# Rotation of the PSUM job banks by one, the last projection moved into the sums bank, and the waits at the start of the score loop rearranged

A Trainium2 kernel in raw Bass, reviewed for correctness before it was run.

## The reference

~~~python
import numpy as np
import jax
import jax.numpy as jnp
def _softmax(x, axis=-1):
    return jax.nn.softmax(x, axis=axis)
def _gelu(x):
    return jax.nn.gelu(x, approximate=True)
def _silu(x):
    return jax.nn.silu(x)
def _sigmoid(x):
    return jax.nn.sigmoid(x)
def _layernorm(x, axis=-1, eps=1e-05):
    m = jnp.mean(x, axis=axis, keepdims=True)
    v = jnp.var(x, axis=axis, keepdims=True)
    return (x - m) / jnp.sqrt(v + eps)
def _scatter_add(tgt, idx, src, axis=0):
    return tgt.at[idx].add(src)
def _segment_sum(src, seg, n):
    return jax.ops.segment_sum(src, seg, n)
kernel_name = 'mk_adj_resnorm_d2_adj_r2_73db6b'
def setup_inputs(seed: int=0):
    np.random.seed(seed)
    _w = jnp.asarray
    def _rec_inputs():
        import jax
        import jax.numpy as jnp
        _gk = jax.random.key(seed)
        x = 7.22e-05 + 1 * jax.random.normal(jax.random.fold_in(_gk, 1), (8, 1024, 256), jnp.float32)
        _w = (1.0 + jnp.arange(1024, dtype=jnp.float32)) ** (-0.5)
        _w = _w / _w.mean()
        _pij = jnp.clip(0.015625 * _w[:, None] * _w[None, :], 0.0, 1.0)
        _a = jax.random.uniform(jax.random.fold_in(_gk, 2), (1024, 1024)) < _pij
        _af = _a.astype(jnp.float32)
        adj = _af
        return (x, adj)
    x, adj = _rec_inputs()
    def _L0_gnn_setup():
        import jax, jax.numpy as jnp
        import numpy as np
        B, N, D = (8, 1024, 256)
        key = jax.random.key(seed)
        k1, k2, k3, k4, k5 = jax.random.split(key, 5)
        neuron_states = jax.random.normal(k1, (B, N, D), dtype=jnp.float32)
        adjacency = jax.random.randint(k2, (N, N), 0, 2).astype(jnp.float32)
        scale = 1.0 / np.sqrt(D)
        Wq = jax.random.normal(k3, (D, D), dtype=jnp.float32) * scale
        Wk = jax.random.normal(k4, (D, D), dtype=jnp.float32) * scale
        Wv = jax.random.normal(k5, (D, D), dtype=jnp.float32) * scale
        return {'neuron_states': neuron_states, 'adjacency': adjacency, 'Wq': Wq, 'Wk': Wk, 'Wv': Wv}
    _L0_gnn_all = _L0_gnn_setup()
    _L0_gnn_in = {k: v for k, v in _L0_gnn_all.items() if k in ('Wq', 'Wk', 'Wv')}
    del _L0_gnn_all
    def _L1_gnn_setup():
        import jax, jax.numpy as jnp
        import numpy as np
        B, N, D, H = (4, 1024, 256, 8)
        HD = D // H
        key = jax.random.key(seed)
        ks = jax.random.split(key, 10)
        x = jax.random.normal(ks[0], (B, N, D), dtype=jnp.float32)
        adj = (jax.random.uniform(ks[1], (N, N)) < 0.1).astype(jnp.float32)
        s = 1.0 / np.sqrt(D)
        Wq = jax.random.normal(ks[2], (D, D), dtype=jnp.float32) * s
        Wk = jax.random.normal(ks[3], (D, D), dtype=jnp.float32) * s
        Wv = jax.random.normal(ks[4], (D, D), dtype=jnp.float32) * s
        Wo = jax.random.normal(ks[5], (D, D), dtype=jnp.float32) * s
        bq = jnp.zeros((D,), jnp.float32)
        bk = jnp.zeros((D,), jnp.float32)
        bv = jnp.zeros((D,), jnp.float32)
        bo = jnp.zeros((D,), jnp.float32)
        return {'x': x, 'adj': adj, 'Wq': Wq, 'bq': bq, 'Wk': Wk, 'bk': bk, 'Wv': Wv, 'bv': bv, 'Wo': Wo, 'bo': bo}
    _L1_gnn_all = _L1_gnn_setup()
    _L1_gnn_in = {k: v for k, v in _L1_gnn_all.items() if k in ('Wq', 'bq', 'Wk', 'bk', 'Wv', 'bv', 'Wo', 'bo')}
    del _L1_gnn_all
    return {'x': x, 'adj': adj, 'L0_gnn_Wq': _L0_gnn_in['Wq'], 'L0_gnn_Wk': _L0_gnn_in['Wk'], 'L0_gnn_Wv': _L0_gnn_in['Wv'], 'L1_gnn_Wq': _L1_gnn_in['Wq'], 'L1_gnn_bq': _L1_gnn_in['bq'], 'L1_gnn_Wk': _L1_gnn_in['Wk'], 'L1_gnn_bk': _L1_gnn_in['bk'], 'L1_gnn_Wv': _L1_gnn_in['Wv'], 'L1_gnn_bv': _L1_gnn_in['bv'], 'L1_gnn_Wo': _L1_gnn_in['Wo'], 'L1_gnn_bo': _L1_gnn_in['bo']}
def reference(x, adj, L0_gnn_Wq, L0_gnn_Wk, L0_gnn_Wv, L1_gnn_Wq, L1_gnn_bq, L1_gnn_Wk, L1_gnn_bk, L1_gnn_Wv, L1_gnn_bv, L1_gnn_Wo, L1_gnn_bo):
    import jax
    import jax.numpy as jnp
    def _L0_gnn_ref(neuron_states, adjacency, Wq, Wk, Wv):
        import jax, jax.numpy as jnp
        import numpy as np
        B, N, D = (8, 1024, 256)
        q = jnp.einsum('bnd,ed->bne', neuron_states, Wq)
        k = jnp.einsum('bnd,ed->bne', neuron_states, Wk)
        v = jnp.einsum('bnd,ed->bne', neuron_states, Wv)
        rel = jnp.einsum('bnd,bmd->bnm', q, k)
        rel = adjacency.T[None, :, :] * rel
        rel = rel / jnp.linalg.norm(rel, axis=2, keepdims=True)
        return jnp.einsum('bnm,bmd->bnd', rel, v)
    def _L1_gnn_ref(x, adj, Wq, bq, Wk, bk, Wv, bv, Wo, bo):
        import jax, jax.numpy as jnp
        import numpy as np
        B, N, D, H = (4, 1024, 256, 8)
        HD = D // H
        b, n, d = x.shape
        q = (x @ Wq + bq).reshape(b, n, H, HD)
        k = (x @ Wk + bk).reshape(b, n, H, HD)
        v = (x @ Wv + bv).reshape(b, n, H, HD)
        scores = jnp.einsum('bqhd,bkhd->bhqk', q, k) / jnp.sqrt(jnp.float32(HD))
        scores = scores + (1.0 - adj)[None, None, :, :] * -1000000000.0
        attn = jax.nn.softmax(scores, axis=-1)
        out = jnp.einsum('bhqk,bkhd->bqhd', attn, v).reshape(b, n, d)
        return out @ Wo + bo
    x = _layernorm(x + _L0_gnn_ref(x, adj, L0_gnn_Wq, L0_gnn_Wk, L0_gnn_Wv), axis=-1)
    x = _layernorm(x + _L1_gnn_ref(x, adj, L1_gnn_Wq, L1_gnn_bq, L1_gnn_Wk, L1_gnn_bk, L1_gnn_Wv, L1_gnn_bv, L1_gnn_Wo, L1_gnn_bo), axis=-1)
    return x
_drawn_inputs = setup_inputs
def setup_inputs(seed=0):
    import zlib
    import numpy as np
    out = dict(_drawn_inputs(seed))
    spreads = {'L1_gnn_bq': (0.0, 0.1),
     'L1_gnn_bk': (0.0, 0.1),
     'L1_gnn_bv': (0.0, 0.1),
     'L1_gnn_bo': (0.0, 0.1)}
    factors = {}
    for name, (base, spread) in spreads.items():
        noise = np.random.default_rng([zlib.crc32(name.encode()), seed]).standard_normal(out[name].shape)
        drawn = base * np.exp(spread * noise) if base else spread * noise
        out[name] = jnp.asarray(drawn.astype(out[name].dtype))
    for name, factor in factors.items():
        out[name] = (out[name] * factor).astype(out[name].dtype)
    return out
~~~

## The kernel before

This version passed the check below.

Parts that the change does not touch are left out, as marked.

~~~python
from contextlib import ExitStack
import numpy as np
import concourse.bass as bass
from concourse import mybir
ALU = mybir.AluOpType
ACT = mybir.ActivationFunctionType
F32 = mybir.dt.float32
F32R = mybir.dt.float32r
B, N, D, H = 8, 1024, 256, 8
HD = D // H
P = 128
C = D // P
T = N // P
HALF = 512
TH = HALF // P
HPG = P // HD
HG = H // HPG
GQ = 256
QT = GQ // P
UPG = QT * HPG
GROUPS = HG * (N // GQ)
UNITS = GROUPS * UPG
MASK = 1.0e9
EPS = 1e-5
QSCALE = -1.0 / float(np.sqrt(np.float32(HD)))
RING = 6
SUMS, COLS = 6, 7
WO_BANK = (COLS, COLS, 1, SUMS)
TURN_AT = 6
PARTS = 3
NRING = 3
ADJ = 4
def job_list():
    jobs = [("xT", c, q) for q in range(2) for c in range(C)]
    jobs += [("G", 0, m) for m in range(C)]
    jobs += [("v0", p) for p in range(T // 2)]
    jobs += [("rel", 0, m) for m in range(T)]
    jobs += [("G", 1, m) for m in range(C)]
    jobs += [("out", 0, t) for t in range(TH)]
    jobs += [("rel", 1, m) for m in range(TURN_AT)]
    jobs += [("x1T", 0, c) for c in range(C)]
    jobs += [("rel", 1, m) for m in range(TURN_AT, T)]
    jobs += [("qk", 0, 0), ("qk", 0, 1)]
    jobs += [("out", 1, t) for t in range(TH)]
    jobs += [("qk", 0, 2), ("v1", 0, 0)]
    jobs += [("x1T", 1, c) for c in range(C)]
    jobs += [("v1", 0, 1)]
    jobs += [("qk", 1, 0), ("qk", 1, 1), ("v1", 1, 0), ("v1", 1, 1)]
    jobs += [("qk", 1, 2), ("qk", 0, 3), ("qk", 1, 3)]
    return jobs
JOBS = job_list()
CUT = [name for name in JOBS if name[0] not in ("out", "v1")]
INDEX = {name: i for i, name in enumerate(JOBS)}
FIRST_BANK = (4 - (len(JOBS) - 2)) % RING
def bank(name):
    return (INDEX[name] + FIRST_BANK) % RING
def done(name):
    return INDEX[name] + 1
def cut_high(name):
    return CUT.index(name) + 1
def act_copies_second(u):
    g, r = divmod(u, UPG)
    return r == 3 or (g >= 6 and r == 2)
def out_bank(g):
    return SUMS if g < GROUPS - 1 else 0
def unit(u):
    g, r = divmod(u, UPG)
    hg, qp = divmod(g, N // GQ)
    qi, j = divmod(r, HPG)
    return g, hg, qp * GQ, qi, j
def build(nc, x, adj, wq0, wk0, wv0, wq1, bq1, wk1, bk1, wv1, bv1, wo1, bo1, out):
    with ExitStack() as ctx:
        def sb(name, shape, dt=F32):
            return ctx.enter_context(nc.sbuf_tensor(name, shape, dt))
        def sem(name):
            return ctx.enter_context(nc.semaphore(name))
        PS = ctx.enter_context(nc.psum_tensor("PS", [P, 8, HALF], F32))
        def overlay(size, *sets):
            found = []
            for one in sets:
                with ExitStack() as place:
                    for name, shape, dt in one:
                        found.append(place.enter_context(nc.sbuf_tensor(name, shape, dt)))
            sb(sets[0][0][0] + "_place", [P, size])
            return found
        negmask = sb("negmask", [P, T, N])
        A0 = sb("A0", [P, 2, C, D], F32R)
        wv0T = sb("wv0T", [P, 2, C, D], F32R)
        w1 = sb("w1", [P, 3, 2, C, D], F32R)
        wo = sb("wo", [P, C, D])
        bqc = sb("bqc", [P, C])
        bkc = sb("bkc", [P, C])
        bvb = sb("bvb", [P, D])
        bob = sb("bob", [P, D])
        ident = sb("ident", [P, P])
        ones = sb("ones", [P, HD])
        pick = sb("pick", [P, 1])
        mhalf = sb("mhalf", [P, T])
        minus = sb("minus", [P, T])
        eps = sb("eps", [P, T])
        xs, x1Tal = overlay(T * D, [("xs", [P, T, D], F32)], [("x1Tal", [P, C, HALF], F32R)])
        x1 = sb("x1", [P, T, D])
        qhi = QO = sb("QO", [P, HG, N])
        qlo = sb("qlo", [P, HG, N])
        k0 = sb("k0", [P, 2, N])
        QS = sb("QS", [P, 2, HPG, GQ])
        KS0 = sb("KS0", [P, HPG, N])
# ... lines 108 to 196 left out
        K_LOADS = (32 * PARTS, 32 * HPG)
        Q_LOADS = 16 * PARTS
# ... lines 199 to 206 left out
        def load_k(sp, hg, cols, inc):
            for j in range(HPG):
                for r in range(HPG if hg else PARTS):
                    sp.dma_start((KS1 if hg else KS0)[r * HD:(r + 1) * HD, j, cols],
                                 (k1 if hg else k0)[j * HD:(j + 1) * HD, r % 2, cols]).then_inc(ks_in[hg][j], inc)
        def load_q(sp, g):
            _, hg, q0, _, _ = unit(g * UPG)
# ... lines 214 to 224 left out
        def _(sp):
# ... lines 226 to 242 left out
            with sp.Fori(0, B) as b:
                for i in range(ADJ, 2 * T):
                    h0, m0 = divmod(i - ADJ, T)
                    sp.wait_ge(drained, 1 + b * len(JOBS) + done(("rel", h0, m0)))
                    load_adj(sp, i)
                first, second = slice(0, HALF), slice(HALF, N)
                sp.wait_ge(drained, 1 + b * len(JOBS) + done(("qk", 0, 0)))
                load_k(sp, 0, first, 16)
                sp.wait_ge(drained, 1 + b * len(JOBS) + done(("qk", 0, 1)))
                load_first_q(sp)
                sp.wait_ge(drained, 1 + b * len(JOBS) + done(("qk", 1, 0)))
                load_k(sp, 0, second, 16)
                sp.wait_ge(drained, 1 + b * len(JOBS) + done(("qk", 1, 2)))
                load_k(sp, 1, slice(0, N), 32)
                sp.wait_ge(drained, 1 + (b + 1) * len(JOBS))
                load_x(sp, (b + 1) % B)
                for g in range(2, GROUPS):
                    sp.wait_ge(scores, 1 + b * UNITS + (g - 1) * UPG)
                    load_q(sp, g)
# ... lines 262 to 270 left out
        def inverse_deviation(pool, b, k, tiles, steps):
            pool.wait_ge(var_ready, b * 4 + k + 1)
            pool.tensor_tensor(rstd[:, tiles], mv[:, tiles, 1], eps[:, tiles], ALU.add).then_inc(pool_step, 1)
            pool.wait_ge(pool_step, steps + 1)
            return pool.tensor_tensor(rstd[:, tiles], rstd[:, tiles], mhalf[:, tiles], ALU.pow)
        @block.gpsimd
        def _(pool):
# ... lines 278 to 291 left out
            with pool.Fori(0, B) as b:
                for h in range(2):
                    tiles = slice(h * TH, (h + 1) * TH)
                    pool.wait_ge(nsq_ready, b * 2 + h + 1)
                    pool.tensor_tensor(rnorm[:, tiles], nsq[:, tiles], mhalf[:, tiles], ALU.pow) \
                        .then_inc(rnorm_ready, 1)
                    for k, part in enumerate((tiles,) if h == 0 else (slice(TH, T - 1), slice(T - 1, T))):
                        inverse_deviation(pool, b, h + k, part, first + b * per + h + k).then_inc(rstd_ready, 1)
                    if h == 0:
                        alone(pool, rstd_ready, b * 3 + 1)
                        for t in range(2):
                            pool.tensor_scalar(x1[:, t], x1[:, t], mv[:, t, 0:1], rstd[:, t:t + 1],
                                               ALU.subtract, ALU.mult).then_inc(x1_ready, 1)
                pool.wait_ge(wo_in, 16 * 3)
                for h in range(2):
                    for t in range(h * TH, (h + 1) * TH):
                        if t == h * TH:
                            pool.wait_ge(bank_filled, b * len(JOBS) + done(("x1T", h, C - 1)))
                        pool.tensor_tensor(x1[:, t], x1[:, t], bob[:], ALU.add).then_inc(x1b_ready, 1)
                for g in range(GROUPS):
                    pool.wait_ge(probs, b * UNITS + (g + 1) * UPG)
                    pool.tensor_tensor(rrow[:], rowsum[:, g * UPG:(g + 1) * UPG], minus[:], ALU.pow) \
                        .then_inc(rrow_ready, 1)
                    alone(pool, rT_filled, 1 + b * GROUPS + g)
                    alone(pool, rrow_ready, b * GROUPS + g + 1)
                    pool.tensor_copy(rexp, rrow[:].rearrange("p (q j a) -> p q j a", q=QT, a=1)
                                     .to_broadcast([P, QT, HPG, HD])).then_inc(rexp_ready, 1)
                steps = first + b * per + 3
                inverse_deviation(pool, b, 3, slice(0, T), steps).then_inc(pool_step, 1)
                pool.wait_ge(pool_step, steps + 2)
                pool.tensor_tensor(shift[:], mv[:, :, 0], rstd[:], ALU.mult).then_inc(pool_step, 1)
                pool.wait_ge(pool_step, steps + 3)
                pool.tensor_tensor(shift[:], shift[:], minus[:], ALU.mult).then_inc(pool_step, 1)
                alone(pool, pool_step, steps + 4)
                for t in range(T):
                    pool.tensor_scalar(x1[:, t], x1[:, t], rstd[:, t:t + 1], shift[:, t:t + 1],
                                       ALU.mult, ALU.add).then_inc(y_ready, 1)
        @block.tensor
        def _(pe):
            mm = nc.tensor.matmul
            for s in (pv_done, scores, rT_filled):
                pe.sem_inc(s, 1)
            def wait_drained(b, name):
                pe.wait_ge(drained, 1 + b * len(JOBS) + done(name))
            def start_job(b, name):
                i = INDEX[name]
                if i >= RING:
                    wait_drained(b, JOBS[i - RING])
                return PS[:, bank(name)]
            def three_passes(to, stationary, moving, first, final):
                for n, (r, k) in enumerate(((0, 0), (0, 1), (1, 0))):
                    last = mm(to, stationary(r), moving(k), start=first and n == 0, stop=final and n == 2)
                return last
            pe.wait_ge(consts, 6)
            pe.wait_ge(w0_in, 16 * 3)
            for m in range(C):
                for c in range(C):
                    mm(PS[:, m, 0:D], w0[:, 0, c, m * P:(m + 1) * P], w0[:, 1, c, :],
                       start=(c == 0), stop=(c == C - 1)).then_inc(setup_pe, 1)
                    nc.tensor.transpose(PS[:, 2 + m, c * P:(c + 1) * P], w0[:, 2, c, m * P:(m + 1) * P],
                                        ident[:]).then_inc(setup_pe, 1)
            pe.wait_ge(setup_dve, 2 * C)
            with pe.Fori(0, B) as b:
                pe.wait_ge(x_in, b * 16 + 16)
                for q in range(2):
                    for c in range(C):
                        to = start_job(b, ("xT", c, q))
                        for i in range(TH):
                            last = nc.tensor.transpose(to[:, i * P:(i + 1) * P],
                                                       xs[:, q * TH + i, c * P:(c + 1) * P], ident[:])
                        last.then_inc(bank_filled, 1)
                def project_g(h):
                    cols = slice(h * HALF, (h + 1) * HALF)
                    to = [start_job(b, ("G", h, m)) for m in range(C)]
                    for k in range(2):
                        if h == 0 and k == 1:
                            wait_drained(b, ("xT", C - 1, 0))
                        for m in range(C):
                            for c in range(C):
                                for r in range(2 - k):
                                    last = mm(to[m], A0[:, r, c, m * P:(m + 1) * P], xT[:, k, c, cols],
                                              start=(k == c == r == 0), stop=(k == 1 and c == C - 1))
                            if k == 1:
                                last.then_inc(bank_filled, 1)
                pe.wait_ge(high, b * len(CUT) + cut_high(("xT", C - 1, 0)))
                pe.wait_ge(wo_drained, 1 + b * (T // 2))
                project_g(0)
                wait_drained(b, ("xT", C - 1, 1))
                for p in range(T // 2):
# ... lines 381 to 388 left out
                def add_squares(h, m):
                    pe.wait_ge(squared, b * 2 * T + h * T + m + 1)
                    g = m % 4
                    mm(PS[g * HD:(g + 1) * HD, SUMS], ones[:], sq[:, m % 2],
                       start=(m < 4), stop=(m >= 4)).then_inc(sums_added, 1)
                def rel_tiles(h, tiles):
# ... lines 395 to 420 left out
                def turn_x1(h):
                    pe.wait_ge(x1_ready, 1 + b * T + (h + 1) * TH)
                    for c in range(C):
                        to = start_job(b, ("x1T", h, c))
                        for i in range(TH):
                            last = nc.tensor.transpose(to[:, i * P:(i + 1) * P],
                                                       x1[:, h * TH + i, c * P:(c + 1) * P], ident[:])
                        last.then_inc(bank_filled, 1)
                def project_qk(h, parts):
                    for w in parts:
                        hg, q = divmod(w, 2)
                        to = start_job(b, ("qk", h, w))
                        for k in range(2):
                            if w == 0:
                                if k:
                                    wait_drained(b, ("x1T", h, C - 1))
                                else:
                                    pe.wait_ge(high, b * len(CUT) + cut_high(("x1T", h, C - 1)))
                            for c in range(C):
                                for r in range(2 - k):
                                    last = mm(to, w1[:, 0 if q else 1, r, c, hg * P:(hg + 1) * P],
                                              x1T[h][k][:, c, :], start=(k == c == r == 0),
                                              stop=(k == 1 and c == C - 1))
                        last.then_inc(bank_filled, 1)
                def values(h, pairs):
                    for p in pairs:
                        to = start_job(b, ("v1", h, p))
                        for i in range(2):
                            t = 2 * p + i
                            for c in range(C):
                                last = three_passes(to[:, i * D:(i + 1) * D],
                                                    lambda r: x1T[h][r][:, c, t * P:(t + 1) * P],
                                                    lambda k: w1[:, 2, k, c, :], c == 0, c == C - 1)
                        last.then_inc(bank_filled, 1)
                rel_tiles(0, range(T))
                project_g(1)
                add_squares(0, T - 2)
                add_squares(0, T - 1)
                wait_drained(b, ("v0", T // 2 - 1))
                out_tiles(0)
                rel_tiles(1, range(TURN_AT))
                turn_x1(0)
                rel_tiles(1, range(TURN_AT, T))
                pe.wait_ge(w1_high, 3)
                pe.wait_ge(w1_low, 3)
                project_qk(0, (0,))
                add_squares(1, T - 2)
                add_squares(1, T - 1)
                project_qk(0, (1,))
                out_tiles(1)
                project_qk(0, (2,))
                values(0, (0,))
                turn_x1(1)
                values(0, (1,))
                project_qk(1, (0, 1))
                values(1, (0, 1))
                project_qk(1, (2,))
                project_qk(0, (3,))
                def score(u):
                    g, hg, q0, qi, j = unit(u)
                    if u >= 2:
                        pe.wait_ge(masked, b * UNITS + u - 1)
                    if qi == 0 and g % 2 == 0:
                        pe.wait_ge(qs_in[0][j], (b * (GROUPS // 2) + g // 2 + 1) * Q_LOADS)
                    if qi == 0 and g % 2 == 1 and g > 1:
                        pe.wait_ge(qs_in[1][j], (b * (GROUPS // 2 - 1) + g // 2) * Q_LOADS)
                    if qi == 0 and q0 == 0:
                        pe.wait_ge(ks_in[hg][j], (b + 1) * K_LOADS[hg])
                    for h in range(2):
                        last = mm(PS[:, 2 * (u % 2) + h], QS[:, g % 2, j, qi * P:(qi + 1) * P].bitcast(F32R),
                                  (KS1 if hg else KS0)[:, j, h * HALF:(h + 1) * HALF].bitcast(F32R),
                                  start=True, stop=True)
                    last.then_inc(scores, 1)
                def turn(u):
                    pe.wait_ge(probs, b * UNITS + u + 1)
                    for k, (free, done) in enumerate(((pt_a, turned_a), (pt_b, turned_b))):
                        pe.wait_ge(free, 1 + b * UNITS + u)
                        for i in range(TH):
                            t = k * TH + i
                            last = nc.tensor.transpose(PS[:, 4 + k, i * P:(i + 1) * P],
                                                       nr[:, u % NRING, t * P:(t + 1) * P], ident[:])
                        last.then_inc(done, 1)
                def outputs(g, t):
                    hg = unit(g * UPG)[1]
                    if t == 0:
                        pe.wait_ge(pt_a, 1 + b * UNITS + (g + 1) * UPG)
                        pe.wait_ge(pt_b, 1 + b * UNITS + (g + 1) * UPG)
                        if g < GROUPS - 1:
                            pe.wait_ge(o_ready, 1 + b * GROUPS + g)
                    for j in range(HPG):
                        h = hg * HPG + j
                        last = mm(PS[j * HD:(j + 1) * HD, out_bank(g), 0:GQ], vs[:, t, h * HD:(h + 1) * HD],
                                  pt[:, g % 2, j, t, :], start=(t == 0), stop=(t == T - 1))
                    if t == T - 1:
                        last.then_inc(pv_done, 1)
                def turn_rowsums(g):
                    pe.wait_ge(rexp_ready, b * GROUPS + g + 1)
                    pe.wait_ge(rT_ready, 1 + b * GROUPS + g)
                    for qi in range(QT):
                        last = nc.tensor.transpose(PS[:, COLS, qi * P:(qi + 1) * P],
                                                   rexp[:, qi].rearrange("p j d -> p (j d)"), ident[:])
                    last.then_inc(rT_filled, 1)
                def project_out(p):
                    if p == 0:
                        pe.wait_ge(wo_in, 16 * 3)
                    pe.wait_ge(o_ready, 1 + b * GROUPS + GROUPS // 2 + p + 1)
                    for i in range(2):
                        t = 2 * p + i
                        for c in range(C):
                            last = mm(PS[:, WO_BANK[p], i * D:(i + 1) * D], QO[:, c, t * P:(t + 1) * P],
                                      wo[:, c, :], start=(c == 0), stop=(c == C - 1))
                    last.then_inc(wo_filled, 1)
                pe.wait_ge(stacks_ready, 2)
                wait_drained(b, ("qk", 1, 1))
                wait_drained(b, ("v1", 1, 0))
                score(0)
                wait_drained(b, ("v1", 1, 1))
                wait_drained(b, ("qk", 1, 2))
                score(1)
                project_qk(1, (3,))
                wait_drained(b, ("qk", 1, 3))
                for u in range(UNITS):
                    g, r = divmod(u, UPG)
                    if u + 2 < UNITS:
                        score(u + 2)
                    if g >= 6 and r == 1:
                        project_out(g - 6)
                    turn(u)
                    if g >= 1:
                        if r == 4:
                            if g >= 6:
                                pe.wait_ge(wo_drained, 1 + b * (T // 2) + g - 5)
                            turn_rowsums(g - 1)
                        outputs(g - 1, r)
                for t in range(T):
                    if t == TH:
                        pe.wait_ge(wo_drained, 1 + b * (T // 2) + 2)
                        turn_rowsums(GROUPS - 1)
                    outputs(GROUPS - 1, t)
                project_out(2)
                project_out(3)
        @block.scalar
        def _(act):
            for s in (pt_a, rT_ready):
                act.sem_inc(s, 1)
            act.wait_ge(setup_pe, 2 * C * C)
            for m in range(C):
                act.activation(A0[:, 0, m, :], PS[:, m, 0:D], ACT.Copy).then_inc(setup_high, 1)
                act.activation(wv0T[:, 0, m, :], PS[:, 2 + m, 0:D], ACT.Copy).then_inc(setup_high, 1)
            act.wait_ge(w1_in, 16 * (3 + 2 * C))
            act.wait_ge(q_scaled, 2)
            for w in range(3):
                act.activation(w1[:, w, 0], w1in[:, w], ACT.Copy).then_inc(w1_high, 1)
            with act.Fori(0, B) as b:
                def fill_wait(name):
                    act.wait_ge(bank_filled, b * len(JOBS) + done(name))
                    return PS[:, bank(name)]
                def high_half(dst, name):
                    act.activation(dst, fill_wait(name), ACT.Copy).then_inc(high, 1)
                for q in range(2):
                    for c in range(C):
                        high_half(xT[:, 0, c, q * HALF:(q + 1) * HALF], ("xT", c, q))
                for m in range(C):
# ... lines 584 to 586 left out
                def rel_high(h, tiles):
                    for m in tiles:
                        i = h * T + m
                        act.wait_ge(drained, 1 + b * len(JOBS) + done(("rel", h, m)))
                        act.activation(rel[:, 0, m, :], rf[:, i % 2], ACT.Copy).then_inc(high, 1)
                        if i >= 2:
                            act.wait_ge(sums_added, b * 2 * T + i - 1)
                        act.activation(sq[:, i % 2], rf[:, i % 2], ACT.Square).then_inc(squared, 1)
                def move_sums(h):
                    act.wait_ge(sums_added, b * 2 * T + (h + 1) * T)
                    if h:
                        act.wait_ge(cols_ready, b * 2 + h)
                    act.activation(sums, PS[:, SUMS], ACT.Copy).then_inc(sums_out, 1)
                def high_x1T(h):
                    for c in range(C):
                        high_half(x1T[h][0][:, c, :], ("x1T", h, c))
                def high_qk(h, parts):
                    for w in parts:
                        hg, q = divmod(w, 2)
                        dst = qhi[:, hg] if q else (k1 if hg else k0)[:, 0]
                        act.activation(dst[:, h * HALF:(h + 1) * HALF].bitcast(F32R), fill_wait(("qk", h, w)),
                                       ACT.Identity, bias=(bqc if q else bkc)[:, hg:hg + 1]).then_inc(high, 1)
                rel_high(0, range(T))
                for m in range(C):
# ... lines 611 to 626 left out
                def rowsums_out(g):
                    act.wait_ge(rT_filled, 1 + b * GROUPS + g + 1)
                    act.wait_ge(o_ready, 1 + b * GROUPS + g)
                    act.activation(rT, PS[:, COLS, 0:GQ], ACT.Copy).then_inc(rT_ready, 1)
                exps(0)
                high_qk(1, (3,))
                exps(1)
                for u in range(UNITS):
                    g, r = divmod(u, UPG)
                    _, _, _, qi, j = unit(u)
                    if u == UPG + HPG - 1:
                        for head in range(HPG):
                            act.wait_ge(ks_in[1][head], (b + 1) * K_LOADS[1])
                    if r == 0 and g >= 2:
                        act.wait_ge(pv_done, 1 + b * GROUPS + g - 1)
                    act.wait_ge(turned_a, b * UNITS + u + 1)
                    act.activation(pt[:, g % 2, j, 0:TH, qi * P:(qi + 1) * P],
# ... lines 644 to 648 left out
                    if u + 2 < UNITS:
                        exps(u + 2)
                    if g >= 1 and r == 6:
                        rowsums_out(g - 1)
                rowsums_out(GROUPS - 1)
        @block.vector
        def _(dve):
# ... lines 656 to 680 left out
            with dve.Fori(0, B) as b:
                def fill_wait(name):
                    dve.wait_ge(bank_filled, b * len(JOBS) + done(name))
                    return PS[:, bank(name)]
                def low_half(dst, hi, name):
                    dve.wait_ge(high, b * len(CUT) + cut_high(name))
                    v.tensor_tensor(dst, PS[:, bank(name)], hi.bitcast(F32), ALU.subtract) \
                        .then_inc(drained, 1)
# ... lines 689 to 700 left out
                def mask_rel(h):
                    def cut_rel(m):
                        i = h * T + m
                        dve.wait_ge(high, b * len(CUT) + cut_high(("rel", h, m)))
                        v.tensor_tensor(rel[:, 1, m, :], rf[:, i % 2], rel[:, 0, m, :].bitcast(F32),
                                        ALU.subtract).then_inc(rel_cut, 1)
                    for m in range(T):
# ... lines 708 to 712 left out
                        v.tensor_tensor(rf[:, i % 2], fill_wait(("rel", h, m)), adjr[:, i % ADJ], ALU.mult) \
                            .then_inc(drained, 1)
                        if m >= 1 and not (h == 1 and m == TURN_AT):
                            cut_rel(m - 1)
                        if h == 1 and m in (2, 3):
                            normalise([m])
                        if h == 1 and m == TURN_AT - 1:
                            cut_rel(m)
                            low_x1T(0)
# ... lines 722 to 725 left out
                def residual(h):
# ... lines 727 to 729 left out
                    for i in range(TH):
                        t = h * TH + i
                        v.scalar_tensor_tensor(out=x1[:, t], in0=fill_wait(("out", h, i))[:, 0:D],
                                               scalar=rnorm[:, t:t + 1], in1=xs[:, t], op0=ALU.mult,
                                               op1=ALU.add).then_inc(drained, 1)
                        dve.wait_ge(drained, 1 + b * len(JOBS) + done(("out", h, i)))
                        v.bn_stats(stats[:, t], x1[:, t]).then_inc(stat_step, 1)
                        if i == TH - 1 or (h == 1 and i == TH - 2):
                            alone(dve, stat_step, b * 2 * T + t + 1)
                            for n in range(h * TH, t + 1) if h == 0 or i < TH - 1 else (t,):
                                last = v.bn_aggr(mv[:, n], stats[:, n])
                            last.then_inc(var_ready, 1)
                        if h == 1 and i == TH - 2:
                            normalise(range(TH, T - 1))
                def normalise(tiles):
                    dve.wait_ge(rstd_ready, b * 3 + (0, 1, 2)[(tiles[0] >= TH) + (tiles[0] == T - 1)] + 1)
                    for t in tiles:
                        v.tensor_scalar(x1[:, t], x1[:, t], mv[:, t, 0:1], rstd[:, t:t + 1],
                                        ALU.subtract, ALU.mult).then_inc(x1_ready, 1)
                def cut(h, parts):
                    for w in parts:
                        hg, q = divmod(w, 2)
                        cols = slice(h * HALF, (h + 1) * HALF)
                        kh = (k1 if hg else k0)
                        hi, lo = (qhi[:, hg], qlo[:, hg]) if q else (kh[:, 0], kh[:, 1])
                        dve.wait_ge(high, b * len(CUT) + cut_high(("qk", h, w)))
                        v.scalar_tensor_tensor(out=lo[:, cols].bitcast(F32R), in0=PS[:, bank(("qk", h, w))],
                                               scalar=(bqc if q else bkc)[:, hg:hg + 1], in1=hi[:, cols],
                                               op0=ALU.add, op1=ALU.subtract).then_inc(drained, 1)
                def add_bv(h, pairs):
                    if h == 0 and pairs[0] == 0:
                        dve.wait_ge(wo_in, 16 * 3)
                    for p in pairs:
                        t = h * TH + 2 * p
                        src = fill_wait(("v1", h, p)).rearrange("p (t d) -> p t d", d=D)
                        v.tensor_tensor(vs[:, t:t + 2, :], src, bvb[:].rearrange("p (a d) -> p a d", a=1)
                                        .to_broadcast([P, 2, D]), ALU.add).then_inc(drained, 1)
# ... lines 767 to 769 left out
                norm_out(0)
                residual(0)
                mask_rel(1)
                cut(0, (0, 1))
                norm_out(1)
                residual(1)
                normalise([T - 1])
                cut(0, (2,))
                add_bv(0, (0,))
                low_x1T(1)
                add_bv(0, (1,))
                cut(1, (0, 1))
                add_bv(1, (0, 1))
                def mask_scores(u):
                    _, _, q0, qi, _ = unit(u)
                    if u >= NRING:
                        dve.wait_ge(turned_b, b * UNITS + u - NRING + 1)
                    alone(dve, scores, 1 + b * UNITS + u + 1)
                    k = 2 * (u % 2)
                    v.tensor_tensor_reduce(out=nr[:, u % NRING], in0=PS[:, k:k + 2].rearrange("p k n -> p (k n)"),
                                           in1=negmask[:, q0 // P + qi], scale=1.0, scalar=3.0e38,
                                           op0=ALU.add, op1=ALU.min,
                                           accum_out=least[:, u:u + 1]).then_inc(masked, 1)
                def group_out(g):
                    _, hg, q0, _, _ = unit(g * UPG)
                    dve.wait_ge(pv_done, 1 + b * GROUPS + g + 1)
                    dve.wait_ge(rT_ready, 1 + b * GROUPS + g + 1)
                    v.tensor_tensor(QO[:, hg, q0:q0 + GQ], PS[:, out_bank(g), 0:GQ], rT, ALU.mult) \
                        .then_inc(o_ready, 1)
                def residual_out(p):
                    if p == 0:
                        dve.wait_ge(x1b_ready, (b + 1) * T)
                    dve.wait_ge(wo_filled, b * (T // 2) + p + 1)
                    dst = x1[:, 2 * p:2 * p + 2, :].rearrange("p t d -> p (t d)")
                    v.tensor_tensor(dst, PS[:, WO_BANK[p]], dst, ALU.add).then_inc(wo_drained, 1)
                def residual_stats(p, i):
                    dve.wait_ge(wo_drained, 1 + b * (T // 2) + p + 1)
                    v.bn_stats(stats[:, 2 * p + i], x1[:, 2 * p + i]).then_inc(stat_step, 1)
                cut(1, (2,))
                mask_scores(0)
                cut(0, (3,))
                mask_scores(1)
                cut(1, (3,))
                for u in range(UNITS):
                    g, r = divmod(u, UPG)
                    _, _, _, qi, j = unit(u)
                    if r == 0 and g >= 2:
                        group_out(g - 2)
                    if u + 2 < UNITS:
                        mask_scores(u + 2)
                    if u == 2 * UPG - 1:
                        for head in range(HPG):
                            dve.wait_ge(ks_in[1][head], (b + 1) * K_LOADS[1])
                    if not act_copies_second(u):
                        dve.wait_ge(turned_b, b * UNITS + u + 1)
                        v.tensor_copy(pt[:, g % 2, j, TH:T, qi * P:(qi + 1) * P],
                                      PS[:, 5].rearrange("p (t q) -> p t q", q=P)).then_inc(pt_b, 1)
                    if g >= 6 and r == 2:
                        residual_out(g - 6)
                    if g >= 6 and r in (4, 5):
                        residual_stats(g - 6, r - 4)
                group_out(GROUPS - 2)
                group_out(GROUPS - 1)
                for p in (2, 3):
                    residual_out(p)
                    for i in range(2):
                        residual_stats(p, i)
                    alone(dve, stat_step, b * 2 * T + T + 2 * p + 2)
                    for t in range(T - 2) if p == 2 else (T - 2, T - 1):
                        last = v.bn_aggr(mv[:, t], stats[:, t])
                last.then_inc(var_ready, 1)
_INS = ["x", "adj", "L0_gnn_Wq", "L0_gnn_Wk", "L0_gnn_Wv", "L1_gnn_Wq", "L1_gnn_bq", "L1_gnn_Wk", "L1_gnn_bk",
        "L1_gnn_Wv", "L1_gnn_bv", "L1_gnn_Wo", "L1_gnn_bo"]
def kernel(**inputs):
    import concourse.bacc as bacc
    from concourse.bass_utils import run_bass_kernel_spmd
    nc = bacc.Bacc("TRN2", target_bir_lowering=False, num_devices=1, dynamic_dma_scratch_size=2048)
    arrays, args = {}, []
    for name in _INS:
        a = np.ascontiguousarray(inputs[name])
        arrays[f"in_{name}"] = a
        args.append(nc.dram_tensor(f"in_{name}", a.shape, mybir.dt.from_np(a.dtype), kind="ExternalInput").ap())
    out = nc.dram_tensor("out_0", (B, N, D), F32, kind="ExternalOutput").ap()
    build(nc, *args, out)
    r = run_bass_kernel_spmd(nc, [arrays], core_ids=[0])
    return r.results[0]["out_0"]
~~~

## The change

The change lets attention scores start earlier after the projections. The job ring is shifted so that its last six jobs end in banks 0 to 5 in the order in which scores and transposes need them. The final projection `("qk", 1, 3)` goes to the idle `SUMS` bank, so its drain on the Vector engine can slip behind the first unit of the score loop. The waits before `score(0)`, `score(1)` and the first `turn` are cut to match. The last group's output moves to bank 2, and the two first-half projections are issued together to keep the tensor engine busy.

~~~diff
--- before.py
+++ after.py
@@ -50,20 +50,21 @@
     return jobs
 JOBS = job_list()
 CUT = [name for name in JOBS if name[0] not in ("out", "v1")]
 INDEX = {name: i for i, name in enumerate(JOBS)}
-FIRST_BANK = (4 - (len(JOBS) - 2)) % RING
+LATE = ("qk", 1, 3)
+FIRST_BANK = (5 - (len(JOBS) - 2)) % RING
 def bank(name):
-    return (INDEX[name] + FIRST_BANK) % RING
+    return SUMS if name == LATE else (INDEX[name] + FIRST_BANK) % RING
 def done(name):
     return INDEX[name] + 1
 def cut_high(name):
     return CUT.index(name) + 1
 def act_copies_second(u):
     g, r = divmod(u, UPG)
     return r == 3 or (g >= 6 and r == 2)
 def out_bank(g):
-    return SUMS if g < GROUPS - 1 else 0
+    return SUMS if g < GROUPS - 1 else 2
 def unit(u):
     g, r = divmod(u, UPG)
     hg, qp = divmod(g, N // GQ)
     qi, j = divmod(r, HPG)
@@ -334,9 +335,9 @@
             def wait_drained(b, name):
                 pe.wait_ge(drained, 1 + b * len(JOBS) + done(name))
             def start_job(b, name):
                 i = INDEX[name]
-                if i >= RING:
+                if i >= RING and name != LATE:
                     wait_drained(b, JOBS[i - RING])
                 return PS[:, bank(name)]
             def three_passes(to, stationary, moving, first, final):
                 for n, (r, k) in enumerate(((0, 0), (0, 1), (1, 0))):
@@ -462,12 +463,11 @@
                 turn_x1(0)
                 rel_tiles(1, range(TURN_AT, T))
                 pe.wait_ge(w1_high, 3)
                 pe.wait_ge(w1_low, 3)
-                project_qk(0, (0,))
+                project_qk(0, (0, 1))
                 add_squares(1, T - 2)
                 add_squares(1, T - 1)
-                project_qk(0, (1,))
                 out_tiles(1)
                 project_qk(0, (2,))
                 values(0, (0,))
                 turn_x1(1)
@@ -530,16 +530,14 @@
                             last = mm(PS[:, WO_BANK[p], i * D:(i + 1) * D], QO[:, c, t * P:(t + 1) * P],
                                       wo[:, c, :], start=(c == 0), stop=(c == C - 1))
                     last.then_inc(wo_filled, 1)
                 pe.wait_ge(stacks_ready, 2)
-                wait_drained(b, ("qk", 1, 1))
-                wait_drained(b, ("v1", 1, 0))
+                wait_drained(b, ("qk", 1, 0))
                 score(0)
                 wait_drained(b, ("v1", 1, 1))
-                wait_drained(b, ("qk", 1, 2))
                 score(1)
                 project_qk(1, (3,))
-                wait_drained(b, ("qk", 1, 3))
+                wait_drained(b, ("qk", 0, 3))
                 for u in range(UNITS):
                     g, r = divmod(u, UPG)
                     if u + 2 < UNITS:
                         score(u + 2)
@@ -808,9 +806,8 @@
                 cut(1, (2,))
                 mask_scores(0)
                 cut(0, (3,))
                 mask_scores(1)
-                cut(1, (3,))
                 for u in range(UNITS):
                     g, r = divmod(u, UPG)
                     _, _, _, qi, j = unit(u)
                     if r == 0 and g >= 2:
@@ -823,8 +820,10 @@
                     if not act_copies_second(u):
                         dve.wait_ge(turned_b, b * UNITS + u + 1)
                         v.tensor_copy(pt[:, g % 2, j, TH:T, qi * P:(qi + 1) * P],
                                       PS[:, 5].rearrange("p (t q) -> p t q", q=P)).then_inc(pt_b, 1)
+                    if u == 0:
+                        cut(1, (3,))
                     if g >= 6 and r == 2:
                         residual_out(g - 6)
                     if g >= 6 and r in (4, 5):
                         residual_stats(g - 6, r - 4)
~~~

## The check

The check is the build for the chip, then a run in the instruction-level simulator with its race detector on. The run must end, and the outputs must be finite and agree with the reference within bounds. The ways it can end:

A. it passes
B. a data race: two accesses to the same memory (SBUF, PSUM or DRAM) that nothing orders, a PSUM bank conflict among them
C. a semaphore race: a wait that different increments can meet, or an increment or clear that is not ordered with a wait and can change what the wait sees
D. deadlock or hang: instructions wait on each other for ever, whether the build finds the cycle, the simulator stops, or the run times out
E. NaN or inf turns up in an output or on the way
F. wrong values: finite, but they differ from the reference by more than the check allows
G. a read of memory that was never written or still holds another tile's data, or an access out of bounds
H. the build refuses the kernel: no space, an operand or instruction that the hardware rules do not allow, or a check of the builder such as low-precision accumulation
I. the chip stops the program with an error

## The review, before the run

**Bank map.** `job_list()` gives 52 jobs. The tail is `("v1",0,1)`=44, `("qk",1,0)`=45, `("qk",1,1)`=46, `("v1",1,0)`=47, `("v1",1,1)`=48, `("qk",1,2)`=49, `("qk",0,3)`=50, `("qk",1,3)`=51. `FIRST_BANK` is (5-50)%6 = 3, formerly 2. Jobs 45 to 50 therefore sit in banks 0, 1, 2, 3, 4, 5, and job 51 in bank 6.

**Start of the scores (least trust).** `score(u)` writes `PS[:, 2 * (u % 2) + h]` for both h.
- `score(1)` writes banks 2 and 3 (jobs 47, 48). The wait on `("v1", 1, 1)` covers both.
- `turn` writes banks 4 and 5 (jobs 49, 50). The wait on `("qk", 0, 3)` covers both.
- `score(0)` writes banks 0 and 1 (jobs 45, 46). The only drain wait is `wait_drained(b, ("qk", 1, 0))`, that is `drained >= 1 + 52b + 46`. The drain of job 46 is the increment that brings the count to 1 + 52b + 47.

Bank 1 still holds `("qk",1,1)`. ACT reads it in `high_qk`, and the Vector engine reads it in the second step of `cut(1, (0, 1))`.

Other edges that might order these reads before the write:
- `start_job` for jobs 49 and 50 waits for jobs 43 and 44 only.
- `project_qk` waits on `high` only for w == 0.
- `ks_in[0][0]` needs the second-half `load_k`, which SP issues after `done(("qk", 1, 0))`, again 46.
- `qs_in[0][0]` comes from `load_first_q`, gated on `("qk", 0, 1)`.
- `stacks_ready` waits for the constant 2 in every trip, so it carries no per-batch edge.

None reaches job 46. The first PE wait that does is the one before `score(1)`, after the write. In practice two value jobs, two projections and a DMA round trip lie between, so values would probably be right. Still, the tensor engine's write to bank 1 is unordered with an ACT read and a Vector read of that bank. The Trainium skill's PSUM page makes such an overlap of two engines in one bank and quadrant a collision, with no hardware arbitration. A detector that follows semaphore order should report it. The old code waited for the last job of both banks.

**LATE in bank 6.**
- Earlier contents: ACT's `move_sums(1)` leads to the norm, then `rnorm`, then the drains of `("out",1,*)`. PE has waited beyond those (count 49) before `score(1)`.
- Next writer: `outputs(0, 0)` waits `pt_b >= 1 + 64b + 8`. The Vector copy of unit 1 follows `cut(1, (3,))` in program order, and ACT's read precedes `exps(1)`. Safe.
- Skipping the ring wait is right, since LATE no longer uses a ring bank.

**Drain counts and progress.** There are still 52 increments per trip, in `JOBS` order. SP's `1 + (b + 1) * len(JOBS)` still covers LATE before `load_x` overwrites the `xs`/`x1Tal` space. `cut(1, (3,))` waits for ACT's `high`, which needs the LATE fill issued after `score(1)` and, ahead of it on ACT, `exps(0)`, whose `mask_scores(0)` precedes this `cut` on the Vector engine. The PE wait for `("qk",0,3)` needs only `mask_scores(0)` and `cut(0, (3,))`. No cycle found.

**Wrap to the next batch.** Jobs 0 to 3 now use banks 3, 4, 5, 0. Their last readers were passed by the `pt_a`/`pt_b` waits in `outputs(7, 0)`. G jobs 4 and 5 use banks 1 and 2, where `project_out(2)` and `outputs(7)` wrote. `wo_drained >= 1 + 4b` precedes `project_g(0)`, and `group_out(7)` precedes those drains. Moving `out_bank` to 2 is consistent. Setup banks 0 to 3 are covered by `setup_dve`.

**`project_qk(0, (0, 1))` together.** Job 35 waits for job 29, `("rel",1,5)`, drained earlier without needing the two delayed `add_squares`. Safe.

**Numerics, shapes, uninitialised reads.** Arithmetic and operand shapes are unchanged. LATE starts with `start=True` on a whole bank. No new unwritten read.

Chances: A 0.14, B 0.79, C 0.02, D 0.01, E 0.00, F 0.02, G 0.01, H 0.01, I 0.00.
Forecast: B.

## The result

The version failed with a data race.

~~~text
PsumBankConflict: PSUM bank conflict (core 0): PE WRITE(PS) and the earlier Activation READ(PS) both use PSUM bank 1, partitions 0-31, and nothing orders them: the earlier instruction is Activation instruction #62 and engine PE is only synchronized with Activation instructions through #61. Two engines may not access one 2048-byte PSUM bank within the same 32-partition quadrant at the same time, reads included and whether or not their bytes overlap (here partitions 0-127 on Activation and 0-127 on PE): the bank is one single-ported RAM per partition and the hardware does not arbitrate. On trn2 the NEFF runs to completion and NRT reports TRAINIUM_NC_ERROR_TYPE_PSUM_COLLISION (NRT_EXEC_COMPLETED_WITH_ERR, code 1004), a colliding read can return corrupted data and a colliding Activation or DVE write is mostly dropped; measured for every pairing of a PE write, an Activation read or write and a DVE read or write in one block, clean across quadrants and across banks. Order the two with a semaphore wait, or put them on different banks. (neuron-cc's scheduler fences such pairs, in a pass concourse does not run; Tile serializes the accesses to each PSUM bank.)
Prior Instruction I-2999 : ACT Activation wait:S[bank_filled]>=R[Activation_tmp_2996] out=[dt.float32r@QO_set+512:[[2048, 128], [1, 512]]] in=[dt.float32@PS_set+512:[[4096, 128], [1, 512]], dt.float32@bqc_set:[[2, 128], [1, 1]], 1, 0] func=ActivationFunctionType.Identity  update:S[high]++1
Current Instruction I-1316 :  PE Matmult out=[dt.float32@PS_set+512:[[4096, 128], [1, 512]]] in=[dt.float32r@KS0_set+512:[[4096, 128], [1, 512]], dt.float32r@QS_set:[[2048, 128], [1, 128]]] start_tensor_calc=True stop_tensor_calc=True tile_size=(128, 128) tile_position=(0, 0)  update:S[scores]++1
~~~

## The repair

A later version passed the same check. Against the failing version:

~~~diff
--- before.py
+++ after.py
@@ -525,19 +525,19 @@
                         pe.wait_ge(wo_in, 16 * 3)
                     pe.wait_ge(o_ready, 1 + b * GROUPS + GROUPS // 2 + p + 1)
                     for i in range(2):
                         t = 2 * p + i
                         for c in range(C):
                             last = mm(PS[:, WO_BANK[p], i * D:(i + 1) * D], QO[:, c, t * P:(t + 1) * P],
                                       wo[:, c, :], start=(c == 0), stop=(c == C - 1))
                     last.then_inc(wo_filled, 1)
                 pe.wait_ge(stacks_ready, 2)
-                wait_drained(b, ("qk", 1, 0))
+                wait_drained(b, ("qk", 1, 1))
                 score(0)
                 wait_drained(b, ("v1", 1, 1))
                 score(1)
                 project_qk(1, (3,))
                 wait_drained(b, ("qk", 0, 3))
                 for u in range(UNITS):
                     g, r = divmod(u, UPG)
                     if u + 2 < UNITS:
                         score(u + 2)
~~~

## Why

**The fault.** The change rotates the job ring but leaves one wait a job short. `FIRST_BANK` becomes (5 - 50) % 6 = 3. `("qk", 1, 0)` is job 45 and goes to bank (45 + 3) % 6 = 0. `("qk", 1, 1)` is job 46 and goes to bank 1. `score(0)` writes `PS[:, 2 * (u % 2) + h]` for h = 0 and 1, so it overwrites banks 0 and 1. The last drain wait in front of it is `wait_drained(b, ("qk", 1, 0))`.

`done` gives INDEX + 1, so that wait is `drained >= 1 + 52b + 46`. The drain of job 46 is the increment to 1 + 52b + 47. The tensor engine may therefore go on after job 45 has been drained, while job 46 may still be being read in bank 1.

**How the message comes about.** The later instruction writes `PS_set+512` from `KS0_set+512` and `QS_set`. That is bank 1, the h = 1 half, with head j = 0: the second matmul of `score(0)`. The earlier one reads `PS_set+512`, adds the `bqc` bias and writes `QO_set+512`. That is `high_qk` for h = 1 and w = 1, the scalar engine's half of job 46.

"Only synchronized with Activation instructions through #61", with the read being #62, fits a wait that stops one job early. The wait on job 45 carries order from the w == 0 step of `cut(1, (0, 1))` on the Vector engine, and through its `high` wait from the scalar engine's read of job 45, but no further.

No other edge that is printed closes the gap:
- `start_job` for jobs 49 and 50 waits for jobs 43 and 44.
- The second-half `load_k` is gated on `("qk", 1, 0)`.
- `load_first_q` is gated on `("qk", 0, 1)`.
- The next wait, on `("v1", 1, 1)`, comes after `score(0)`.

**The old code.** There `FIRST_BANK` was 2. Banks 0 and 1 held jobs 46 and 47, and the two waits named `("qk", 1, 1)` and `("v1", 1, 0)`. The rotation puts jobs 45 and 46 there, and the later of the two is `("qk", 1, 1)`. The new wait names the earlier one.

**The repair.** One line changes: `wait_drained(b, ("qk", 1, 1))`. It requires 1 + 52b + 47. That increment belongs to the `cut` of job 46, which waits on `high` for the scalar engine's read of the same job. Both readers of bank 1 are then finished. Since the Vector engine drains in job order, bank 0 is covered too. This is a real ordering, so it cures the fault and does not merely silence the check.

The rest of the change stays as it was in the version that passed. As far as this check goes, that clears the `LATE` job in `SUMS`, the skipped ring wait, `out_bank` returning 2, the joined `project_qk(0, (0, 1))`, the moved `cut(1, (3,))`, and the shorter waits before `score(1)` and the score loop.

**Not settled.** The message shows one conflict. It does not report the Vector engine's read of bank 1 in `cut`, which the same gap leaves unordered by the code. Nothing shows whether the accesses overlap in time, or whether the outputs would have been wrong.

## On a chip

It could do harm: the Trainium skill's PSUM page says that two engines in one bank and quadrant at once raise `PSUM_COLLISION`, and that colliding reads mostly return wrong data. A scalar-engine read still outstanding when the score matmul starts could also see scores in place of the projection, which follows from the code. No chip run is shown, and the two value jobs and two projections in between make an actual overlap a matter of timing.

## The review in hindsight

The review forecast B and named the bank, the two instructions and the missing edge. The deciding step was to recompute the ring for jobs 45 to 50 and set it against the banks that `score(0)` writes. The sentence "The drain of job 46 is the increment that brings the count to 1 + 52b + 47" put the shortfall at exactly one increment.

It then looked for an edge that might order the accesses by another route (`start_job`, `high`, `ks_in`, `qs_in`, `stacks_ready`) and closed each one. The tool's "through #61" against a read at #62 agrees with this. The review named both the scalar and the Vector read, and the tool reported the scalar one.

The places it called safe are unchanged in the version that passed: `LATE` in bank 6, the drain counts, the wrap to the next batch and the joined projections. Its remark that values "would probably be right" was a guess about timing that no run above tests. The forecast was B all the same.

## What to carry to other kernels

When a ring of PSUM banks is rotated, write out which job each bank holds before and after. Then check that the waits in front of a writer covering several banks reach the latest job among them, and that the counter they wait on rises in job order. Waiting for the earliest alone, with no other edge, leaves the others open, even if a long stretch of work lies between. Look for an ordering edge by bank and engine, including the engine that reads first and is only reached through another engine's wait.
